# A change to a kernel

A Trainium2 kernel in raw Bass. Each change is traced through the code before it is run; then its result is given, and at the end why.

## The inputs

The reference program's inputs, by name, type and shape:

~~~text
x: float32 [6250, 256]
src: int32 [100000]
dst: int32 [100000]
edge_attr_64: float32 [100000, 64]
edge_type_6: int32 [100000]
edge_weight: float32 [100000]
node_type_3: int32 [6250]
L0_gnn_ln_g: float32 [256]
L0_gnn_ln_b: float32 [256]
L0_gnn_Wq: float32 [256, 256]
L0_gnn_bq: float32 [256]
L0_gnn_Wk: float32 [256, 256]
L0_gnn_bk: float32 [256]
L0_gnn_Wv: float32 [256, 256]
L0_gnn_bv: float32 [256]
L0_gnn_Wo: float32 [256, 256]
L0_gnn_bo: float32 [256]
L0_gnn_Wdk: float32 [256, 64]
L0_gnn_bdk: float32 [256]
L0_gnn_Wdv: float32 [256, 64]
L0_gnn_bdv: float32 [256]
L1_gnn_Wk: float32 [3, 256, 256]
L1_gnn_bk: float32 [3, 256]
L1_gnn_Wq: float32 [3, 256, 256]
L1_gnn_bq: float32 [3, 256]
L1_gnn_Wv: float32 [3, 256, 256]
L1_gnn_bv: float32 [3, 256]
L1_gnn_Wa: float32 [3, 256, 256]
L1_gnn_ba: float32 [3, 256]
L1_gnn_rel_pri: float32 [6, 4]
L1_gnn_rel_att: float32 [6, 4, 64, 64]
L1_gnn_rel_msg: float32 [6, 4, 64, 64]
L1_gnn_skip: float32 [3]
L1_gnn_ln_g: float32 [3, 256]
L1_gnn_ln_b: float32 [3, 256]
~~~

## The kernel

This version passes the check below. Parts that the changes do not touch are left out, as marked.

~~~python
from contextlib import ExitStack
import numpy as np
import concourse.bass as bass
from concourse import mybir
F32 = mybir.dt.float32
F32R = mybir.dt.float32r
BF16 = mybir.dt.bfloat16
I32 = mybir.dt.int32
ALU = mybir.AluOpType
ACT = mybir.ActivationFunctionType
AX = mybir.AxisListType.X
ds = bass.ds
P = 128
N, E, D, R = 6250, 100000, 256, 64
TYPES, RELS, HEADS = 3, 6, 4
DK = D // HEADS
# ... lines 17 to 31 left out
T0, T1 = 4, 3
CH0, CH1 = T0 * P, T1 * P
U = 8
# ... lines 35 to 37 left out
PARTS = 3
Q_ROW = PARTS * D + 2
# ... lines 40 to 46 left out
    def slot(self, depth):
        return self.off % depth
# ... lines 49 to 59 left out
def wait(eng, sem, item, lag=0, per=1, extra=0):
    value = item.count(lag, per, extra)
    if not (isinstance(value, int) and value <= 0):
        eng.wait_ge(sem, value)
# ... lines 64 to 70 left out
def run_stages(eng, n, stages, unroll):
    most = max(lag for lag, _ in stages)
# ... lines 73 to 87 left out
def run_chunks(eng, steps, stages):
    most = max(lag for lag, _ in stages)
    for s in range(2 * U):
        for lag, f in stages:
            if s >= lag:
                f(Item(s // U, s % U - lag, U))
    with eng.Fori(2, steps) as i:
        for u in range(U):
            for lag, f in stages:
                f(Item(i, u - lag, U))
    for e in range(most):
        for lag, f in stages:
            if e < lag:
                f(Item(steps, e - lag, U))
def halves(ap):
    return ap.rearrange("(c p) n -> p c n", p=P)
def build(nc, x, rec, edge_feat_t, node_type, w0, out):
    with ExitStack() as top:
# ... lines 106 to 123 left out
        acc_d = dram("acc1_table", [(SUBS + 1) * SEG, HEADS * (DK + 1)])
# ... lines 125 to 132 left out
        before = nc.snapshot_sems()
# ... lines 134 to 138 left out
        c.update(w1=w1, w1_loaded=w1_loaded)
# ... lines 140 to 145 left out
def prepare(nc, c):
# ... lines 147 to 149 left out
    with ExitStack() as ctx:
        def sb(name, shape, dt=F32):
            return ctx.enter_context(nc.sbuf_tensor(name, shape, dt))
# ... lines 153 to 201 left out
        filled = sem("prep_filled")
# ... lines 203 to 213 left out
        with nc.Block() as block:
            @block.sync
            def _(sp):
# ... lines 217 to 237 left out
            def _(pool):
# ... lines 239 to 246 left out
            def _(act):
                act.wait_ge(clipped, 1)
                act.wait_ge(filled, 1)
# ... lines 250 to 252 left out
            def _(pe):
# ... lines 254 to 278 left out
            def _(dve):
# ... lines 280 to 284 left out
                dve.memset(half_pi[:], float(np.pi) / 2).then_inc(filled, 1)
# ... lines 286 to 397 left out
                m0, m1 = CH0 // MINI, CH1 // MINI
# ... lines 399 to 411 left out
def nodes_0(nc, c):
# ... lines 413 to 415 left out
    with ExitStack() as ctx:
        def sb(name, shape, dt=F32):
            return ctx.enter_context(nc.sbuf_tensor(name, shape, dt))
        def ps(name, shape):
            return ctx.enter_context(nc.psum_tensor(name, shape, F32))
# ... lines 421 to 438 left out
        xnT_p = [ps(f"xnT_p{k}", [P, HALF, GROUP]) for k in range(2)]
        q_p = [ps(f"q_p{k}", [GROUP, D]) for k in range(2)]
        kv_p = [ps(f"kv_p{k}", [GROUP, 2 * D]) for k in range(2)]
# ... lines 442 to 455 left out
        with nc.Block() as block:
            @block.sync
            def _(sp):
# ... lines 459 to 486 left out
            def _(pool):
# ... lines 488 to 503 left out
            def _(act):
# ... lines 505 to 533 left out
                def first_part(it):
# ... lines 535 to 538 left out
                    act.copy(q_parts[k][0:GROUP, 0:D], q[k][:]).then_inc(q_first, 1)
                def second_part(it):
                    k = it.slot(4)
                    wait(act, q_left, it)
                    act.copy(q_parts[k][0:GROUP, D:2 * D], q_rest[k][:]).then_inc(q_second, 1)
# ... lines 544 to 546 left out
            def _(dve):
                def node_of(k):
                    return q_parts[k][:, PARTS * D:Q_ROW].bitcast(F32)
# ... lines 550 to 607 left out
            def _(pe):
# ... lines 609 to 629 left out
def edges_0(nc, c):
    sem, sems = c["sem"], c["sems"]
    w0 = c["w0"]
    with ExitStack() as ctx:
        def sb(name, shape, dt=F32):
            return ctx.enter_context(nc.sbuf_tensor(name, shape, dt))
        def ps(name, shape):
            return ctx.enter_context(nc.psum_tensor(name, shape, F32))
        LAST = 96
# ... lines 639 to 646 left out
        ones = sb("edge_ones", [LAST + 1 - R, CH0])
# ... lines 648 to 660 left out
        gates_p = [ps(f"gates_p{t}", [P, 2 * D]) for t in range(T0)]
        qe_p = ps("qe_p", [P, T0, D])
        hotT_p = ps("hotT_p", [GROUP, T0, P])
        sum_p = ps("sum_p", [GROUP, 2, D])
        w_loaded, filled = sem("w_edge_loaded"), sem("edge0_filled")
# ... lines 666 to 675 left out
        LOADS = 3
        def first_of(s):
            return q_blk[s][:, PARTS * D:Q_ROW].bitcast(F32)
        with nc.Block() as block:
            @block.sync
            def _(sp):
                sp.wait_ge(filled, 1)
# ... lines 683 to 685 left out
                steps = chunk_steps(sp, c["steps0"])
# ... lines 687 to 728 left out
                run_chunks(sp, steps, ((0, load), (5, store)))
                sp.wait_ge(stored, Item(steps, -1, U).count(per=16))
# ... lines 731 to 733 left out
            def _(pool):
                steps = chunk_steps(pool, c["steps0"])
                def gather(it):
                    k = it.slot(U)
                    wait_slot(pool, loaded, it, LOADS)
# ... lines 739 to 754 left out
                run_chunks(pool, steps, ((1, split_rest), (0, gather)))
            @block.scalar
            def _(act):
                steps = chunk_steps(act, c["steps0"])
                def split_lead(it):
                    k, s = it.slot(2), it.slot(U)
                    wait_slot(act, loaded, it, LOADS)
                    wait(act, gates_summed, it, 2, per=T0)
                    act.copy(parts[k][0:R, :], feat[s][:]).then_inc(lead_ready, 1)
                    act.copy(lead[k][0:R, :], feat[s][:]).then_inc(lead_ready, 1)
                def hot_out(it):
# ... lines 766 to 768 left out
                    act.copy(hotT[k][:], hotT_p[:]).then_inc(hotT_ready, 1)
# ... lines 770 to 780 left out
                run_chunks(act, steps, ((1, hot_out), (0, split_lead), (2, attn_silu), (1, gates_silu)))
            @block.vector
            def _(dve):
                dve.memset(w_raw[R:LAST + 1, :], 0.0).then_inc(filled, 1)
                dve.memset(ones[:], 1.0).then_inc(filled, 1)
                for k in range(U):
                    dve.memset(total[k][:], 0.0).then_inc(filled, 1)
                dve.wait_ge(filled, U + 2)
                for k in range(2):
                    dve.tensor_copy(lead[k][R:LAST + 1, :], ones[:])
# ... lines 791 to 799 left out
                steps = chunk_steps(dve, c["steps0"])
                def locate(it):
                    k, s = it.slot(2), it.slot(U)
                    wait_slot(dve, loaded, it, LOADS)
# ... lines 804 to 816 left out
                def q_times_k(it):
# ... lines 818 to 820 left out
                    dve.tensor_tensor(qk[k][:], qe_p[:], kv[s][:, :, 0:D], ALU.mult).then_inc(qk_ready, 1)
# ... lines 822 to 850 left out
                run_chunks(dve, steps, ((2, q_times_k), (0, locate), (2, scores), (0, one_hot), (2, weights),
                                        (3, add_total), (2, messages)))
            @block.tensor
            def _(pe):
                pe.wait_ge(w_ready, 1)
                steps = chunk_steps(pe, c["steps0"])
# ... lines 857 to 871 left out
                def q_of_edges(it):
# ... lines 873 to 875 left out
                    for t in range(T0):
                        for j in range(PARTS):
                            ins = pe.matmul(qe_p[:, t, :], hotT[k][:, t, :], q_blk[s][0:GROUP, j * D:(j + 1) * D],
                                            start=j == 0, stop=j == PARTS - 1)
# ... lines 880 to 888 left out
                run_chunks(pe, steps, ((3, sum_messages), (1, q_of_edges), (1, edge_gates), (0, turn)))
def nodes_1(nc, c):
# ... lines 891 to 894 left out
    with ExitStack() as ctx:
        def sb(name, shape, dt=F32):
            return ctx.enter_context(nc.sbuf_tensor(name, shape, dt))
        def ps(name, shape):
            return ctx.enter_context(nc.psum_tensor(name, shape, F32))
# ... lines 900 to 921 left out
        agg_p = ps("agg_out_p", [P, 2, D])
        hT_p = ps("hT_p", [P, HALF, P])
        kv_p = ps("kv1_p", [P, 2 * D])
        q_p = ps("q1_p", [P, 2, D])
        PAIRS = RELS // 2
        rel_p = [ps(f"rel_p{k}", [P, 2, D]) for k in range(PAIRS)]
# ... lines 928 to 943 left out
        def rounds(eng, sem_list, it, depth, per=16):
# ... lines 945 to 949 left out
        with nc.Block() as block:
            @block.sync
            def _(sp):
# ... lines 953 to 983 left out
            def _(pool):
# ... lines 985 to 1013 left out
            def _(act):
                act.copy(w_lead[:], w_raw[:]).then_inc(w_lead_ready, 1)
                act.wait_ge(scaled, RELS * HALF)
                act.copy(a_lead[:], a_raw[:]).then_inc(w_lead_ready, 1)
                def agg_out(it):
# ... lines 1019 to 1021 left out
                    act.copy(aggT[k][:], aggT_p).then_inc(aggT_ready, 1)
# ... lines 1023 to 1033 left out
                def h_lead(it):
# ... lines 1035 to 1037 left out
                    act.copy(hT_lead[k][:], hT_p[:]).then_inc(hT_lead_ready, 1)
                def q_lead(it):
# ... lines 1040 to 1042 left out
                    act.copy(qT_lead[k][:], qT_p).then_inc(qT_lead_ready, 1)
                def rel_out(it):
# ... lines 1045 to 1047 left out
                    for pair in range(1, PAIRS):
                        ins = act.copy(qrel[k][:, 2 * pair * D:2 * (pair + 1) * D],
# ... lines 1050 to 1053 left out
            def _(dve):
# ... lines 1055 to 1109 left out
                    wait(dve, qT_lead_ready, it)
                    wait(dve, rel_summed, it, 2)
                    dve.tensor_tensor(qT_rest[k][:], qT_p, qT_lead[k][:], ALU.subtract).then_inc(qT_split, 1)
                def rel_out(it):
                    k = it.slot(2)
                    wait(dve, rel_summed, it)
                    rounds(dve, rel_stored, it, 2)
                    dve.tensor_copy(qrel[k][:, 0:2 * D], rel_p[0][:].rearrange("n r d -> n (r d)")).then_inc(rel_dve, 1)
                run_stages(dve, BATCHES, ((6, q_rest), (2, residual), (3, scale), (4, h_rest), (5, kvq_out),
                                          (7, rel_out)), UN)
            @block.tensor
            def _(pe):
                kind = pe.alloc_register("weight_kind")
                def turn_agg(it):
                    k = it.slot(UN)
                    wait_slot(pe, gathered, it)
                    wait(pe, x1_ready, it, 1)
                    for j in range(HALF):
                        ins = pe.transpose(aggT_p[:, j, :], agg_xh[k][:, j * P:(j + 1) * P], c["ident"][:])
                    ins.then_inc(aggT_turned, 1)
                def out_project(it):
                    k = it.slot(2)
                    wait(pe, aggT_ready, it)
                    for j in range(HALF):
                        ins = pe.matmul(agg_p[:, 1, :], aggT[k][:, j, :], w_o[:, j, :],
                                        start=j == 0, stop=j == HALF - 1)
                    ins.then_inc(out_summed, 1)
                def turn_h(it):
                    k = it.slot(UN)
                    wait(pe, h1_ready, it)
                    wait(pe, hT_split, it, 1)
                    for j in range(HALF):
                        ins = pe.transpose(hT_p[:, j, :], h1[k][:, j * P:(j + 1) * P], c["ident"][:])
                    ins.then_inc(hT_turned, 1)
                def project(it):
                    k = it.slot(2)
                    pe.reg_load(kind, c["type_of"][0:1, ds(it.index, 1)])
                    t = pe.snap(kind, min_val=0, max_val=TYPES - 1)
                    wait(pe, hT_split, it)
                    if isinstance(it.i, int) and it.index == 0:
                        pe.wait_ge(w_ready, 2)
                    def sum_parts(dst, cols):
                        for a in range(HALF):
                            lead, rest = hT_lead[k][:, a, :], hT_rest[k][:, a, :]
                            row = ds(t * HALF + a, 1)
                            pe.matmul(dst, lead, w_lead[:, row, cols], start=a == 0, stop=False)
                            pe.matmul(dst, lead, w_rest[:, row, cols], start=False, stop=False)
                            ins = pe.matmul(dst, rest, w_lead[:, row, cols], start=False, stop=a == HALF - 1)
                        return ins
                    wait(pe, kv_ready, it, 1)
                    sum_parts(kv_p[:], slice(0, 2 * D)).then_inc(kv_summed, 1)
                    wait(pe, qT_split, it, 1)
                    sum_parts(q_p[:, 0, :], slice(2 * D, 3 * D)).then_inc(q_summed, 1)
                def turn_q(it):
                    wait(pe, q_ready, it)
                    for j in range(HALF):
                        ins = pe.transpose(qT_p[:, j, :], q[it.slot(2)][:, j * P:(j + 1) * P], c["ident"][:])
                    ins.then_inc(qT_turned, 1)
                def relate(it):
                    k = it.slot(2)
                    wait(pe, qT_split, it)
                    wait(pe, rel_act, it, 1)
                    wait(pe, rel_dve, it, 1)
                    for pair in range(PAIRS):
                        rels = slice(2 * pair, 2 * pair + 2)
                        for a in range(HALF):
                            dst = rel_p[pair][:, :, a * P:(a + 1) * P]
                            pe.matmul(dst, qT_lead[k][:, a, :], a_lead[:, a, rels, :], start=True, stop=False)
                            pe.matmul(dst, qT_lead[k][:, a, :], a_rest[:, a, rels, :], start=False, stop=False)
                            ins = pe.matmul(dst, qT_rest[k][:, a, :], a_lead[:, a, rels, :], start=False, stop=True)
                    ins.then_inc(rel_summed, 1)
                run_stages(pe, BATCHES, ((6, turn_q), (2, out_project), (4, turn_h), (5, project), (1, turn_agg),
                                         (7, relate)), UN)
def edges_1(nc, c):
    sem, sems = c["sem"], c["sems"]
    w0 = c["w0"]
    with ExitStack() as ctx:
        def sb(name, shape, dt=F32):
            return ctx.enter_context(nc.sbuf_tensor(name, shape, dt))
        def ps(name, shape, dt=F32):
# ... lines 1190 to 1195 stand in the diff
        par = [sb(f"par1{k}", [P, 3]) for k in range(U)]
        kv = [sb(f"kv1c{k}", [P, T1, 2 * D]) for k in range(U)]
        dist = [sb(f"dist{k}", [SEG, CH1]) for k in range(2)]
        mask = [sb(f"mask{k}", [SEG, CH1]) for k in range(4)]
        local = [sb(f"local1{k}", [P, T1]) for k in range(2)]
        hot = [sb(f"hot1{k}", [P, T1, SEG]) for k in range(U)]
        hotT = [sb(f"hotT1{k}", [SEG, CH1]) for k in range(4)]
        qk = [sb(f"qk1{k}", [P, T1, HEADS, DK]) for k in range(2)]
        score = [sb(f"score{k}", [P, T1, HEADS]) for k in range(4)]
        rest = [[sb(f"score_rest{k}{j}", [P, T1, HEADS]) for j in range(PARTS - 1)] for k in range(2)]
        parts = [sb(f"score_parts{k}", [P, T1, PARTS, HEADS], BF16) for k in range(2)]
        partsT = [sb(f"score_partsT{k}", [PARTS * HEADS, CH1], BF16) for k in range(2)]
        junk = [sb(f"masked_scores{k}", [SEG, HEADS, CH1]) for k in range(2)]
        top = [sb(f"top{k}", [SEG, HEADS]) for k in range(U)]
        old = [sb(f"old{k}", [SEG, HEADS]) for k in range(U)]
        peak = [sb(f"peak{k}", [SEG, HEADS]) for k in range(U)]
        drop = [sb(f"drop{k}", [SEG, HEADS]) for k in range(U)]
        fade = [sb(f"fade{k}", [SEG, HEADS]) for k in range(U)]
        diff = [sb(f"diff{k}", [P, T1, HEADS]) for k in range(2)]
        capped = [sb(f"capped{k}", [P, T1, HEADS]) for k in range(2)]
        wv = [sb(f"wv{k}", [P, T1, HEADS, DK + 1]) for k in range(2)]
        faded = [sb(f"faded{k}", [SEG, HEADS, DK + 1]) for k in range(2)]
# ... lines 1218 to 1224 stand in the diff
        loaded, gathered = sems("edge1_loaded", U), sems("kv1_gathered", U)
        dist_ready, mask_ready, local_ready, hot_ready, hotT_ready = sem("dist1"), sem("mask1"), sem("local1"), sem("hot1"), sem("hotT1")
        qe_ready, qk_ready, score_ready = sem("qe1"), sem("qk1"), sem("score1")
        split_ready = sem("score_split")
        partsT_turned, partsT_ready, spread_ready = sem("partsT_turned"), sem("partsT_ready"), sem("score_spread")
        top_ready, old_ready, peak_ready, drop_ready = sem("top_ready"), sem("old_ready"), sem("peak_ready"), sem("drop_ready")
        of_edge_ready, diff_ready, capped_ready = sem("peak_of_edge"), sem("diff_ready"), sem("capped_ready")
# ... lines 1232 to 1238 stand in the diff
                sp.dma_start(spread_head[:], w0["spread_head"]).then_inc(const_loaded, 16)
                steps = chunk_steps(sp, c["steps1"])
                blk, k_in, first, n, at, row, later, done = (sp.alloc_register(name + "1") for name in (
                    "blk", "k_in", "first", "n", "at", "row", "later", "done"))
                used = [sp.alloc_register(f"used1{k}") for k in range(U)]
                sp.reg_mov(blk, 0)
                sp.reg_mov(k_in, 0)
                def load(it):
                    k = it.slot(U)
                    b = sp.snap(blk, min_val=0, max_val=SUBS)
                    sp.reg_load((first, n), c["runs1"][0:1, ds(b, 1), :])
                    sp.reg_mul(at, k_in, CH1 // MINI)
                    sp.reg_add(at, at, first)
                    sp.reg_mul(at, at, MINI)
                    edge = sp.snap(at, min_val=0, max_val=EP - CH1)
                    sp.reg_alu(row, blk, SUBS - 1, ALU.min)
                    sub = sp.snap(row, min_val=0, max_val=SUBS - 1)
                    sp.reg_alu(later, k_in, 1, ALU.min)
                    flag = sp.snap(later, min_val=0, max_val=1)
                    wait(sp, acc_ready, it, U)
                    sp.sem_inc(held, 1)
                    sp.dma_start(rec[k][:], c["rec_d"][ds(edge, CH1), :].rearrange("(p t) f -> p t f", t=T1)
                                 ).then_inc(loaded[k], 16)
                    sp.dma_start(qrel[k][:], c["qrel_d"][ds(sub * SEG, SEG), :]).then_inc(loaded[k], 16)
                    sp.dma_start(key[k][:], c["key_d"][:, ds(edge, CH1)].to_broadcast([SEG, CH1])
                                 ).then_inc(loaded[k], 16)
                    sp.dma_start(par[k][:], w0["par1"][ds(flag * P, P), ds(sub * 3, 3)]).then_inc(loaded[k], 16)
                    sp.reg_mov(used[k], blk)
                    sp.reg_add(k_in, k_in, 1)
                    sp.reg_alu(done, k_in, n, ALU.is_ge)
                    sp.reg_add(blk, blk, done)
                    sp.reg_alu(blk, blk, SUBS, ALU.min)
                    sp.reg_alu(done, 1, done, ALU.subtract)
                    sp.reg_mul(k_in, k_in, done)
                def store(it):
                    k = it.slot(U)
                    b = sp.snap(used[k], min_val=0, max_val=SUBS)
                    wait(sp, acc_ready, it)
                    sp.sem_inc(held, 1)
                    wait(sp, stored, it, 1, per=16)
                    sp.sem_inc(held, 1)
                    sp.dma_start(c["acc_d"][ds(b * SEG, SEG), :], acc[k][:].rearrange("s h e -> s (h e)")
                                 ).then_inc(stored, 16)
                run_chunks(sp, steps, ((0, load), (6, store)))
                sp.wait_ge(stored, Item(steps, -1, U).count(per=16))
# ... lines 1284 to 1290 stand in the diff
                    wait(pool, summed, it, U)
                    pool.sem_inc(held, 1)
                    for t in range(T1):
                        ins = pool.tensor_scalar(hot[it.slot(U)][:, t, :], c["iota"][:],
                                                 local[it.slot(2)][:, t:t + 1], None, ALU.is_equal)
                    ins.then_inc(hot_ready, 1)
                def gather(it):
                    k = it.slot(U)
                    wait_slot(pool, loaded, it, LOADS)
                    pool.sem_inc(held, 1)
                    wait(pool, wv_ready, it, U)
                    pool.sem_inc(held, 1)
                    for t in range(T1):
                        pool.indirect_dma_start(
                            kv[k][:, t, :], None, c["kv1_d"],
                            bass.IndirectOffsetOnAxis(ap=rec[k][:, t, 0:1].bitcast(I32), axis=0)
                        ).then_inc(gathered[k], 16)
                def fade_acc(it):
                    s, last = it.slot(U), it.prev().slot(U)
                    hold(pool, held, fade_ready, it.count())
                    wait(pool, acc_ready, it, 1)
                    pool.sem_inc(held, 1)
                    pool.tensor_tensor(faded[it.slot(2)][:], acc[last][:], fade[s][:].rearrange(
                        "s (h o) -> s h o", o=1).to_broadcast([SEG, HEADS, DK + 1]), ALU.mult).then_inc(faded_ready, 1)
                run_chunks(pool, steps, ((5, fade_acc), (1, one_hot), (0, gather)))
            @block.scalar
            def _(act):
                steps = chunk_steps(act, c["steps1"])
                def distances(it):
                    s = it.slot(U)
                    wait_slot(act, loaded, it, LOADS)
                    wait(act, hotT_ready, it, 2)
                    act.activation(dist[it.slot(2)][:].rearrange("s (t p) -> s t p", p=P),
                                   key[s][:].rearrange("s (p t) -> s t p", t=T1), ACT.Abs,
                                   bias=par[s][0:SEG, 0:1]).then_inc(dist_ready, 1)
                def transposed_hot(it):
                    wait(act, dist_ready, it)
                    wait(act, of_edge_ready, it, 4)
                    wait(act, mask_ready, it, 4)
                    act.activation(hotT[it.slot(4)][:], dist[it.slot(2)][:], ACT.Relu, bias=c["one"][0:SEG, :],
                                   scale=-1.0).then_inc(hotT_ready, 1)
                def masks(it):
                    k = it.slot(4)
                    wait(act, hotT_ready, it)
                    wait(act, top_ready, it, 4, per=HEADS)
                    act.activation(mask[k][:], hotT[k][:], ACT.Identity, bias=c["minus_big"][0:SEG, :],
                                   scale=BIG).then_inc(mask_ready, 1)
                def weights(it):
                    k, s = it.slot(2), it.slot(U)
                    wait(act, capped_ready, it)
                    wait(act, summed, it, 2)
                    act.activation(wv[k][:, :, :, DK], capped[k][:], ACT.Exp).then_inc(weight_ready, 1)
                    wait(act, drop_ready, it)
                    wait(act, faded_ready, it, U)
                    act.activation(fade[s][:], drop[s][:], ACT.Exp).then_inc(fade_ready, 1)
                    wait(act, weight_ready, it)
                    wait_slot(act, gathered, it, T1)
                    for t in range(T1):
                        for h in range(HEADS):
                            ins = act.activation(wv[k][:, t, h, 0:DK], kv[s][:, t, D + h * DK:D + (h + 1) * DK],
                                                 ACT.Copy, scale=wv[k][:, t, h, DK:DK + 1])
                    ins.then_inc(wv_ready, 1)
# ... lines 1353 to 1367 stand in the diff
                    wait_slot(dve, loaded, it, LOADS)
                    wait(dve, hot_ready, it, 2)
                    dve.tensor_scalar(local[it.slot(2)][:], rec[s][:, :, 2], par[s][:, 1:2], None,
                                      ALU.subtract).then_inc(local_ready, 1)
                def q_times_k(it):
                    k, s = it.slot(2), it.slot(U)
                    wait(dve, qe_ready, it)
                    wait_slot(dve, gathered, it, T1)
                    wait(dve, score_ready, it, 2)
                    dve.tensor_tensor(qk[k][:].rearrange("p t h e -> p t (h e)"), qe_p[:, 0:T1, :], kv[s][:, :, 0:D],
                                      ALU.mult).then_inc(qk_ready, 1)
                def scores(it):
                    wait(dve, qk_ready, it)
                    wait(dve, diff_ready, it, 4)
                    dve.tensor_reduce(score[it.slot(4)][:], qk[it.slot(2)][:], AX, ALU.add).then_inc(score_ready, 1)
                def lead_part(j):
                    def f(it):
                        k = it.slot(2)
                        if j == 0:
                            wait(dve, score_ready, it)
                            wait(dve, partsT_turned, it, 2)
                        else:
                            dve.wait_ge(split_ready, it.count(1, 4, 2 * j))
                        src = score[it.slot(4)] if j == 0 else rest[k][j - 1]
                        dve.tensor_copy(parts[k][:, :, j, :], src[:]).then_inc(split_ready, 1)
                    return f
                def rest_part(j):
                    def f(it):
                        k = it.slot(2)
                        dve.wait_ge(split_ready, it.count(1, 4, 2 * j + 1))
                        src = score[it.slot(4)] if j == 0 else rest[k][j - 1]
                        if j == 0:
                            dve.tensor_tensor(rest[k][0][:], src[:], parts[k][:, :, j, :],
                                              ALU.subtract).then_inc(split_ready, 1)
                        else:
                            dve.tensor_tensor(parts[k][:, :, j + 1, :], src[:], parts[k][:, :, j, :],
                                              ALU.subtract).then_inc(split_ready, 1)
                    return f
                def maxima(h):
                    def f(it):
                        k, s = it.slot(2), it.slot(U)
                        if h == 0:
                            wait(dve, spread_ready, it)
                            dve.sem_inc(held, 1)
                            wait(dve, mask_ready, it)
                            dve.sem_inc(held, 1)
                            wait(dve, top_ready, it, 2, per=HEADS)
                            dve.sem_inc(held, 1)
                            wait(dve, peak_ready, it, U)
                            dve.sem_inc(held, 1)
                        dve.tensor_tensor_reduce(junk[k][:, h, :], score_p[:, h, :], mask[it.slot(4)][:], 1.0, -BIG,
                                                 ALU.add, ALU.max, top[s][:, h:h + 1]).then_inc(top_ready, 1)
                    return f
                def old_peak(it):
                    s = it.slot(U)
                    wait(dve, drop_ready, it, U)
                    wait(dve, peak_ready, it, 1)
                    dve.tensor_scalar(old[s][:], peak[it.prev().slot(U)][:], par[s][0:SEG, 2:3], None,
                                      ALU.add).then_inc(old_ready, 1)
                def new_peak(it):
                    s = it.slot(U)
                    wait(dve, old_ready, it)
                    wait(dve, top_ready, it, per=HEADS)
                    wait(dve, of_edge_ready, it, U)
                    dve.scalar_tensor_tensor(peak[s][:], top[s][:], FLOOR, old[s][:], ALU.max,
                                             ALU.max).then_inc(peak_ready, 1)
                def peak_drop(it):
                    s = it.slot(U)
                    wait(dve, peak_ready, it)
                    wait(dve, fade_ready, it, U)
                    dve.tensor_tensor(drop[s][:], old[s][:], peak[s][:], ALU.subtract).then_inc(drop_ready, 1)
                def below_peak(it):
                    wait(dve, of_edge_ready, it)
                    wait(dve, capped_ready, it, 2)
                    dve.tensor_tensor(diff[it.slot(2)][:], score[it.slot(4)][:], peak_p[:],
                                      ALU.subtract).then_inc(diff_ready, 1)
                def cap(it):
                    wait(dve, diff_ready, it)
                    wait(dve, weight_ready, it, 2)
                    dve.tensor_scalar(capped[it.slot(2)][:], diff[it.slot(2)][:], 0.0, None,
                                      ALU.min).then_inc(capped_ready, 1)
                def add_acc(it):
                    wait(dve, summed, it)
                    wait(dve, faded_ready, it)
                    wait(dve, stored, it, U, per=16)
                    dve.tensor_tensor(acc[it.slot(U)][:], faded[it.slot(2)][:], sum_p[:], ALU.add).then_inc(acc_ready, 1)
                run_chunks(dve, steps, ((2, q_times_k), (4, below_peak), (2, scores), (4, cap), (0, locate),
                                        (3, maxima(0)), (2, lead_part(0)), (3, maxima(1)), (2, rest_part(0)),
                                        (3, maxima(2)), (2, lead_part(1)), (3, maxima(3)), (2, rest_part(1)),
                                        (3, old_peak), (5, add_acc), (3, new_peak), (3, peak_drop)))
# ... lines 1458 to 1464 stand in the diff
                    wait(pe, hotT_ready, it)
                    wait(pe, qk_ready, it, 1)
# ... lines 1467 to 1472 stand in the diff
                    wait(pe, partsT_ready, it, 1)
                    for t in range(T1):
                        ins = pe.transpose(partsT_p[:, t * P:(t + 1) * P],
                                           parts[k][:, t].rearrange("p j h -> p (j h)"), identity[:])
                    ins.then_inc(partsT_turned, 1)
                def spread(it):
                    k = it.slot(2)
                    wait(pe, partsT_ready, it)
                    wait(pe, top_ready, it, 1, per=HEADS)
                    for h in range(HEADS):
                        for t in range(T1):
                            cols = slice(t * P, (t + 1) * P)
                            ins = pe.matmul(score_p[:, h, cols], spread_head[:, h, :], partsT[k][:, cols],
                                            start=True, stop=True)
                    ins.then_inc(spread_ready, 1)
                def peaks_of_edges(it):
                    k = it.slot(4)
                    wait(pe, peak_ready, it)
                    wait(pe, diff_ready, it, 1)
                    for t in range(T1):
                        ins = pe.matmul(peak_p[:, t, :], hotT[k][:, t * P:(t + 1) * P], peak[it.slot(U)][:],
                                        start=True, stop=True)
                    ins.then_inc(of_edge_ready, 1)
                def sum_values(it):
                    k, s = it.slot(2), it.slot(U)
                    wait(pe, wv_ready, it)
                    wait(pe, hot_ready, it)
                    wait(pe, acc_ready, it, 1)
                    for t in range(T1):
# ... lines 1502 to 1508 stand in the diff
    w0 = c["w0"]
    UN = 4
    KINDS = TYPES * HALF
    ROW = HEADS * (DK + 1)
    with ExitStack() as ctx:
        def sb(name, shape, dt=F32):
            return ctx.enter_context(nc.sbuf_tensor(name, shape, dt))
        def ps(name, shape):
            return ctx.enter_context(nc.psum_tensor(name, shape, F32))
        m_rel = sb("m_rel", [P, RELS, HALF, P])
        w_raw, w_a = sb("w_a_raw", [P, KINDS, D]), sb("w_a", [P, KINDS, D])
        typed = sb("typed", [P, TYPES, 3 * D])
        skip, gain, keep_h = sb("skip", [P, TYPES]), sb("gain", [P, TYPES]), sb("keep_h", [P, TYPES])
        who_in = [sb(f"who_in_o{k}", [P, 2], I32) for k in range(UN)]
        who_out = [sb(f"who_out_o{k}", [P, 2], I32) for k in range(UN)]
        acc = [sb(f"acc_in{k}", [P, RELS * ROW]) for k in range(UN)]
        x1h1 = [sb(f"x1h1_o{k}", [P, 2 * D]) for k in range(UN)]
        x1, h1 = [t[:, 0:D] for t in x1h1], [t[:, D:2 * D] for t in x1h1]
        stay = [sb(f"stay{k}", [P, 1]) for k in range(UN)]
        base = [sb(f"base{k}", [P, D]) for k in range(UN)]
        other = [sb(f"other{k}", [P, D]) for k in range(UN)]
        under = [sb(f"under{k}", [P, D]) for k in range(UN)]
        mass = [sb(f"mass_o{k}", [P, RELS * HEADS]) for k in range(2)]
        inv = [sb(f"inv{k}", [P, RELS * HEADS]) for k in range(2)]
        here = [sb(f"here{k}", [P, RELS]) for k in range(2)]
        count = [sb(f"count{k}", [P, 1]) for k in range(UN)]
        most = [sb(f"count_or_one{k}", [P, 1]) for k in range(UN)]
        per_rel = [sb(f"per_rel{k}", [P, 1]) for k in range(UN)]
        present = [sb(f"present{k}", [P, 1]) for k in range(UN)]
        absent = [sb(f"absent{k}", [P, 1]) for k in range(UN)]
        mean = [sb(f"mean{k}", [P, RELS, D]) for k in range(2)]
        meanT = [sb(f"meanT{k}", [P, RELS, HALF, P]) for k in range(2)]
        tT = [sb(f"tT{k}", [P, HALF, P]) for k in range(2)]
        mixed = [sb(f"mixed{k}", [P, D]) for k in range(UN)]
        stat = [sb(f"stat_o{k}", [P, 6]) for k in range(UN)]
        mv = [sb(f"mv_o{k}", [P, 2]) for k in range(UN)]
        std = [sb(f"std_o{k}", [P, 1]) for k in range(UN)]
        rstd = [sb(f"rstd_o{k}", [P, 1]) for k in range(UN)]
        rstd_here = [sb(f"rstd_here{k}", [P, 1]) for k in range(UN)]
        shift = [sb(f"shift_o{k}", [P, 1]) for k in range(UN)]
        normed = [sb(f"normed{k}", [P, D]) for k in range(UN)]
        res = [sb(f"res{k}", [P, D]) for k in range(UN)]
        PAIRS = RELS // 2
        meanT_p = [ps(f"meanT_p{k}", [P, 2, HALF, P]) for k in range(PAIRS)]
        tT_p = ps("tT_p", [P, HALF, P])
        trans_p = ps("trans_p", [P, D])
        w_loaded, gain_ready, w_ready = sem("w_out_loaded"), sem("gain_ready"), sem("w_out_ready")
        who_in_loaded, who_out_loaded = sems("who_in_o_loaded", UN), sems("who_out_o_loaded", UN)
        x_loaded, gathered = sems("x1h1_loaded", UN), sems("acc_gathered", UN)
        mass_ready, inv_ready, here_ready, count_ready = sem("mass_o"), sem("inv_o"), sem("here_o"), sem("count_o")
        most_ready, per_rel_ready, present_ready = sem("most_o"), sem("per_rel"), sem("present_o")
        mean_ready, meanT_turned, meanT_ready = sem("mean_o"), sem("meanT_turned"), sem("meanT_ready")
        tT_summed, tT_ready, trans_summed = sem("tT_summed"), sem("tT_ready"), sem("trans_summed")
        stay_ready, base_ready, other_ready, under_ready = sem("stay_o"), sem("base_o"), sem("other_o"), sem("under_o")
        mixed_ready, stat_ready, var_ready, std_ready = sem("mixed_o"), sem("stat_o"), sem("var_o"), sem("std_o")
        rstd_ready, here_scaled, shift_ready, normed_ready = sem("rstd_o"), sem("rstd_here"), sem("shift_o"), sem("normed_o")
        scaled_ready, res_ready = sem("scaled_o"), sem("res_o")
        stored, held = sems("out_stored", UN), sem("out_held")
        WEIGHTS = 4
        acc_rows = c["acc_d"].rearrange("(n r) f -> n (r f)", r=RELS)[0:NP, :]
        def rounds(eng, sem_list, it):
            if not (isinstance(it.i, int) and it.index < UN):
                eng.wait_ge(sem_list[it.slot(UN)], it.round(0) * 16)
        def of_heads(k):
            return acc[k][:].rearrange("n (m e) -> n m e", e=DK + 1)
        def type_of(eng, reg, it):
            eng.reg_load(reg, c["type_of"][0:1, ds(it.index, 1)])
            return eng.snap(reg, min_val=0, max_val=TYPES - 1)
        with nc.Block() as block:
            @block.sync
            def _(sp):
                for dst, src in ((m_rel[:], w0["m_rel"]), (w_raw[:], w0["w_a"].rearrange("(a p) n -> p a n", p=P)),
                                 (typed[:].rearrange("p t n -> p (t n)"),
                                  w0["typed"].rearrange("t (o n) -> o (t n)", o=1).to_broadcast([P, TYPES * 3 * D])),
                                 (skip[:], w0["skip"].to_broadcast([P, TYPES]))):
                    sp.dma_start(dst, src).then_inc(w_loaded, 16)
                def load_in(it):
                    k = it.slot(UN)
                    rows = ds(it.index * P, P)
                    rounds(sp, gathered, it)
# ... lines 1589 to 1606 left out
            def _(pool):
# ... lines 1608 to 1644 left out
            def _(act):
                act.wait_ge(w_loaded, 16 * WEIGHTS)
                act.activation(gain[:], skip[:], ACT.Sigmoid).then_inc(gain_ready, 1)
                def mean_out(it):
                    k = it.slot(2)
                    wait(act, tT_summed, it, 2)
                    for pair in range(PAIRS):
                        act.wait_ge(meanT_turned, it.count(1, PAIRS, pair + 1))
                        act.copy(meanT[k][:, 2 * pair:2 * pair + 2], meanT_p[pair][:]).then_inc(meanT_ready, 1)
                def sum_out(it):
# ... lines 1655 to 1657 left out
                    act.copy(tT[k][:], tT_p[:]).then_inc(tT_ready, 1)
# ... lines 1659 to 1671 left out
            def _(dve):
# ... lines 1673 to 1683 left out
                def masses(it):
# ... lines 1685 to 1690 left out
                    dve.tensor_scalar(here[k][:], of_heads(s)[:, ::HEADS, DK], 0.5, None, ALU.is_gt).then_inc(here_ready, 1)
# ... lines 1692 to 1699 left out
                def means(it):
# ... lines 1701 to 1704 left out
                    dve.tensor_tensor(mean[k][:].rearrange("n r (h e) -> n (r h) e", e=DK), of_heads(s)[:, :, 0:DK],
                                      inv[k][:].rearrange("n (m o) -> n m o", o=1).to_broadcast(
                                          [P, RELS * HEADS, DK]), ALU.mult).then_inc(mean_ready, 1)
# ... lines 1708 to 1793 left out
            def _(pe):
# ... lines 1795 to 1827 left out
def device_arrays(a):
# ... lines 1829 to 1835 left out
    rec[:, 0] = padded(f("src").astype(np.int32, copy=False), EP)
    rec[:, 1] = padded(f("dst").astype(np.int32, copy=False), EP, RELS * N)
    rec[:, 2] = padded(f("edge_type_6").astype(np.int32, copy=False), EP)
# ... lines 1839 to 1841 left out
    for h in range(HEADS):
# ... lines 1843 to 1851 left out
    spread_head = np.zeros((PARTS, HEADS, HEADS, SEG), np.float32)
    for h in range(HEADS):
        spread_head[:, h, h, :] = 1.0
    return {
# ... lines 1856 to 1858 left out
        "node_type": padded(f("node_type_3").astype(np.int32, copy=False), NP)[None, :],
# ... lines 1860 to 1869 left out
        "ahead": np.ascontiguousarray(np.stack([np.tri(GROUP, k=-1).T, np.ones((GROUP, GROUP))], 1).astype(np.float32)),
# ... lines 1871 to 1882 left out
        "spread_head": spread_head.reshape(PARTS * HEADS, HEADS, SEG).astype(mybir.dt.np(BF16)),
# ... lines 1884 to 1900 left out
~~~

## The check

Each version is built for the chip and then run in the instruction-level simulator with its race detector on. The run must end, and the outputs must be finite and agree with the reference within bounds. A version can fail by a data race, a semaphore race, a deadlock, NaN or inf, wrong values, a read of memory that it has not written, or a refusal by the build. The simulator fills memory that was never written with NaN and refuses most reads of bytes that still belong to an earlier tile.

## Change 1, to the kernel above

~~~diff
--- before.py
+++ after.py
@@ -1190,6 +1190,8 @@
             return ctx.enter_context(nc.psum_tensor(name, shape, dt))
         spread_head = sb("spread_head", [HEADS * PARTS, HEADS, SEG], BF16)
         identity = sb("ident_bf16", [P, P], BF16)
+        WARM = 6
+        ones = sb("warm_ones", [P, D], BF16)
         rec = [sb(f"rec1{k}", [P, T1, 4]) for k in range(U)]
         key = [sb(f"key{k}", [SEG, CH1]) for k in range(U)]
         qrel = [sb(f"qrel1{k}", [SEG, D]) for k in range(U)]
@@ -1218,7 +1220,8 @@
         acc = [sb(f"acc{k}", [SEG, HEADS, DK + 1]) for k in range(U)]
         qe_p = ps("qe1_p", [P, 4, D])
         score_p = ps("score_p", [SEG, HEADS, CH1])
-        partsT_p = ps("partsT_p", [PARTS * HEADS, CH1], BF16)
+        turn_p = ps("turn_p", [P, 4 * D], BF16)
+        partsT_p, warm_p = turn_p[0:PARTS * HEADS, 0:CH1], turn_p[:, 2 * D:4 * D].bitcast(F32)
         peak_p = ps("peak_p", [P, T1, HEADS])
         sum_p = ps("sum1_p", [SEG, HEADS, DK + 1])
         const_loaded, filled = sem("edge1_consts"), sem("edge1_filled")
@@ -1232,7 +1235,7 @@
         weight_ready, fade_ready, wv_ready = sem("weight1"), sem("fade_ready"), sem("wv_ready")
         summed, faded_ready, acc_ready = sem("wv_summed"), sem("faded_ready"), sem("acc_ready")
         stored, held = sem("acc_stored"), sem("edge1_held")
-        LOADS = 4
+        LOADS, FILLS = 4, U + 2
         with nc.Block() as block:
             @block.sync
             def _(sp):
@@ -1284,7 +1287,7 @@
                 sp.sem_inc(held, 1)
             @block.gpsimd
             def _(pool):
-                pool.wait_ge(filled, U + 1)
+                pool.wait_ge(filled, FILLS)
                 steps = chunk_steps(pool, c["steps1"])
                 def one_hot(it):
                     hold(pool, held, local_ready, it.count())
@@ -1353,15 +1356,16 @@
                 def partsT_out(it):
                     wait(act, partsT_turned, it)
                     wait(act, spread_ready, it, 2)
-                    act.copy(partsT[it.slot(2)][:], partsT_p[:]).then_inc(partsT_ready, 1)
+                    act.copy(partsT[it.slot(2)][:], partsT_p).then_inc(partsT_ready, 1)
                 run_chunks(act, steps, ((1, transposed_hot), (2, masks), (0, distances), (4, weights), (2, partsT_out)))
             @block.vector
             def _(dve):
                 for k in range(U):
                     dve.memset(peak[k][:], 0.0)
                     dve.memset(acc[k][:], 0.0).then_inc(filled, 1)
+                dve.memset(ones[:], 1.0).then_inc(filled, 1)
                 dve.tensor_copy(identity[:], c["ident"][:]).then_inc(filled, 1)
-                dve.wait_ge(filled, U + 1)
+                dve.wait_ge(filled, FILLS)
                 steps = chunk_steps(dve, c["steps1"])
                 def locate(it):
                     s = it.slot(U)
@@ -1458,7 +1462,7 @@
             @block.tensor
             def _(pe):
                 pe.wait_ge(const_loaded, 16)
-                pe.wait_ge(filled, U + 1)
+                pe.wait_ge(filled, FILLS)
                 steps = chunk_steps(pe, c["steps1"])
                 def q_of_edges(it):
                     k, s = it.slot(4), it.slot(U)
@@ -1467,6 +1471,10 @@
                     for t in range(T1):
                         ins = pe.matmul(qe_p[:, t, :], hotT[k][:, t * P:(t + 1) * P], qrel[s][:], start=True, stop=True)
                     ins.then_inc(qe_ready, 1)
+                def keep_warm(it):
+                    wait(pe, partsT_ready, it, 1)
+                    for _ in range(WARM):
+                        pe.matmul(warm_p, identity[:], ones[:], start=True, stop=True)
                 def turn_parts(it):
                     k = it.slot(2)
                     wait(pe, split_ready, it, per=4)
@@ -1502,7 +1510,7 @@
                         ins = pe.matmul(sum_p[:], hot[s][:, t, :], wv[k][:, t].rearrange("p h e -> p (h e)"),
                                         start=t == 0, stop=t == T1 - 1)
                     ins.then_inc(summed, 1)
-                run_chunks(pe, steps, ((5, sum_values), (1, q_of_edges), (2, turn_parts), (3, peaks_of_edges),
+                run_chunks(pe, steps, ((5, sum_values), (1, q_of_edges), (2, keep_warm), (2, turn_parts), (3, peaks_of_edges),
                                        (2, spread)))
 def nodes_out(nc, c):
     sem, sems = c["sem"], c["sems"]
~~~

### Trace

1. Hunks in order.
   - Lines 1190: new `WARM = 6` and SBUF `ones` `[P, D]` BF16, 512 bytes per partition.
   - Lines 1218: PSUM `partsT_p` `[12, 384]` BF16 becomes `turn_p` `[P, 1024]` BF16, with two views, `partsT_p` and `warm_p`.
   - Line 1232: new constant `FILLS = U + 2`.
   - Lines 1284, 1353, 1458: the Pool, DVE and PE waits on `filled` change to `FILLS`; DVE gains a memset of `ones`; `act.copy` reads `partsT_p` without `[:]`.
   - Lines 1467 and 1502: new PE stage `keep_warm`, lag 2, placed before `turn_parts`; it uses `partsT_ready`, `identity`, `ones` and `warm_p`.

2. SBUF growth is 512 bytes. The large printed tensors are `kv` 8×3×512×4 = 49152, `key` 12288, `junk` 12288, `hot` at most 12288, `qrel` 8192 and `acc` 8320. All tensors of this function come to about 137 KB, while the Trainium skill's SBUF page gives about 208 KiB usable. The persistent tensors held in `c` are left out, so the full total cannot be formed; the growth is small.

3. PSUM space. `qe_p` is 4×256×4 = 4096 bytes, two banks. `score_p` is 4×384×4 = 6144 bytes, three banks. `turn_p` is 1024×2 = 2048 bytes, exactly one bank. `peak_p` is 48 bytes and `sum_p` 4×65×4 = 1040 bytes, one bank each if padded. The sum is 2+3+1+1+1 = 8 banks, which is the size of PSUM. Packed without padding, `turn_p` would start at 10240, a bank boundary, and fill bytes 10240 to 12287. Either way it owns one bank.

4. The views. `partsT_p = turn_p[0:12, 0:384]` covers bytes 0 to 767 of the bank on partitions 0 to 11. `turn_p[:, 512:1024].bitcast(F32)` covers bytes 1024 to 2047, which is 256 fp32 columns on 128 partitions. The byte ranges are disjoint and the fp32 start is a multiple of 4. The same slice-then-bitcast form occurs in `q_blk[s][:, PARTS * D:Q_ROW].bitcast(F32)`. `partsT_p` is now an access pattern; `partsT_p[:, t * P:(t + 1) * P]` slices it further to `[12, 128]`, and `act.copy(partsT[...][:], partsT_p)` gets `[12, 384]`, the shape of `partsT`. No printed use of `partsT_p` is left unadapted.

5. Operands of the new matmul: `pe.matmul(warm_p, identity[:], ones[:], start=True, stop=True)`. The stationary operand is `[128, 128]` BF16, the moving operand `[128, 256]` BF16, the output `[128, 256]` fp32 of 1024 bytes inside one bank. K is 128 for both, the moving width is below 512, and the output is fp32 in PSUM, so the instruction is legal.

6. Who writes `ones` and `identity`, and do the counts on `filled` meet? DVE increments are U = 8 from the `acc` memsets, 1 from `dve.memset(ones[:], 1.0).then_inc(filled, 1)` and 1 from the `identity` copy: 10. `FILLS` is 8 + 2 = 10. Pool, DVE and PE all wait for 10, and the printed ACT and SP openings do not wait on it. A wait for the full total cannot be met by a subset of increments, so it covers every one of those writes. `ones` and `identity` are complete before PE's first warm matmul. A forgotten waiter at `U + 1` would be a risk; the three printed waits all changed.

7. Does a warm matmul collide with ACT in the shared bank? The Trainium skill's PSUM page says that a TensorE write and a ScalarE read in one bank and quadrant at once raise a collision even at disjoint columns. ACT reads quadrant 0 of the bank in `partsT_out`; `warm_p` covers all quadrants. So the order must be complete. The following steps test it.

8. First trips. At s = 2 PE runs `keep_warm(0)`: `wait(pe, partsT_ready, it, 1)` has a count of 0 and is skipped. No ACT read has been released, because `partsT_out(0)` waits for `partsT_turned` at 1, incremented by the last transpose of `turn_parts(0)`, later on PE. At s = 3 `keep_warm(1)` waits for `partsT_ready >= 1`, which is incremented by the ACT copy of item 0 on completion. The six matmuls thus start after that read ended. Then `turn_parts(1)` writes the transposes and increments `partsT_turned` to 2, releasing ACT's copy of item 1.

9. A middle trip, item 20: `keep_warm(20)` waits for `partsT_ready >= 20`, so copies 0 to 19 are done. Copy 20 needs `partsT_turned >= 21`, attached to a transpose that PE issues after the six matmuls. The PSUM and TensorE pages state that matmuls complete in program order and PSUM writes land in issue order, so the warm writes are finished when that increment fires. Could the next warm burst start before copy 20 ends? `keep_warm(21)` waits for 21, so no. The ACT read is bounded on both sides.

10. The tail. For `e = 0, 1` the epilogue runs the lag-2 stages for items `8*steps - 2` and `8*steps - 1` in the same order, `keep_warm` then `turn_parts`. No warm burst follows the last transpose, and the last copy feeds the chain to the final stores. Nothing writes the bank late.

11. Written bits. Each warm matmul has `start=True`, which clears the bits of the whole bank in four quadrants, `partsT_p` included. Does that spoil a live partial sum or the transposed values? The skill says only bits are cleared, not data, and a 1- or 2-byte transpose never accumulates. Live values are absent at that point anyway: item n-1 has been copied, and item n is not yet written. Nothing accumulates in this bank; `sum_p`, the only chain with `start=t == 0`, is in another one if padded, and in the packed layout begins past 12288. No loss results.

12. Successive warm matmuls overwrite the same 256 columns without a semaphore. Both are TensorE with K = 128, hence one full row tile, and land in issue order. The existing accumulation loops likewise issue consecutive writes to one region on the same engine. `warm_p` is never read, so its contents of 1.0 reach no output.

13. New waits and deadlock. Is `partsT_ready` at lag 1 a new dependency at an earlier place? The next stage on PE, `turn_parts`, already has `wait(pe, partsT_ready, it, 1)`, with no stage between. ACT's `partsT_out(n-1)` needs `partsT_turned` at n and `spread_ready` from item n-3; PE issued both in earlier rounds. So the wait is reachable and adds no edge to the graph that `turn_parts` did not have. `wait(pe, split_ready, it, per=4)` remains after it, and DVE's split needs `partsT_turned` only from two items back.

14. Side effects on neighbours: six matmuls of 256 columns delay PE, but every consumer is held by a semaphore rather than by time. The DVE memset stands among initial writes to other tensors. `identity` and `ones` are written once, before the loop, so PE's repeated reads meet no writer.

15. Forecast. No fault was found. The riskiest access is the warm write sharing a bank with ACT's read of `partsT_p`; it is closed by `wait(pe, partsT_ready, it, 1)` before the burst and by `partsT_turned` on the transposes after it. The residual risk is an unseen builder rule on the bitcast PSUM view or an unseen SBUF total. The version should pass.

Verdict before the run: it passes the check (chance of passing: 94 in 100).

### Result

The version passed the check. It also gave the right result on a Trainium2 chip.

## Why change 1 passed

A near version failed with a data race:

~~~text
PsumBankConflict: PSUM bank conflict (core 0): DVE READ(qe1_p) and the earlier PE WRITE(qe1_p) both use PSUM bank 1, partitions 0-31, and nothing orders them: the earlier instruction is PE instruction #8399 and engine DVE is only synchronized with PE instructions through #8393.
Prior Instruction I-14613 :  PE Matmult out=[dt.float32@qe1_p_set+768:[[1024, 128], [1, 256]]] in=[dt.bfloat16@warm_ones_set:[[256, 128], [1, 256]], dt.bfloat16@ident_bf16_set:[[128, 128], [1, 128]]] start_tensor_calc=True stop_tensor_calc=True tile_size=(128, 128) tile_position=(0, 0) 
[cut]
~~~

From that version to this one:

~~~diff
--- before.py
+++ after.py
@@ -1221,5 +1221,6 @@
         qe_p = ps("qe1_p", [P, 4, D])
         score_p = ps("score_p", [SEG, HEADS, CH1])
-        partsT_p = ps("partsT_p", [PARTS * HEADS, CH1], BF16)
+        turn_p = ps("turn_p", [P, 4 * D], BF16)
+        partsT_p, warm_p = turn_p[0:PARTS * HEADS, 0:CH1], turn_p[:, 2 * D:4 * D].bitcast(F32)
         peak_p = ps("peak_p", [P, T1, HEADS])
         sum_p = ps("sum1_p", [SEG, HEADS, DK + 1])
@@ -1356,5 +1357,5 @@
                     wait(act, partsT_turned, it)
                     wait(act, spread_ready, it, 2)
-                    act.copy(partsT[it.slot(2)][:], partsT_p[:]).then_inc(partsT_ready, 1)
+                    act.copy(partsT[it.slot(2)][:], partsT_p).then_inc(partsT_ready, 1)
                 run_chunks(act, steps, ((1, transposed_hot), (2, masks), (0, distances), (4, weights), (2, partsT_out)))
             @block.vector
@@ -1472,6 +1473,7 @@
                     ins.then_inc(qe_ready, 1)
                 def keep_warm(it):
+                    wait(pe, partsT_ready, it, 1)
                     for _ in range(WARM):
-                        pe.matmul(qe_p[:, T1, :], identity[:], ones[:], start=True, stop=True)
+                        pe.matmul(warm_p, identity[:], ones[:], start=True, stop=True)
                 def turn_parts(it):
                     k = it.slot(2)
@@ -1509,5 +1511,5 @@
                                         start=t == 0, stop=t == T1 - 1)
                     ins.then_inc(summed, 1)
-                run_chunks(pe, steps, ((5, sum_values), (1, q_of_edges), (0, keep_warm), (2, turn_parts), (3, peaks_of_edges),
+                run_chunks(pe, steps, ((5, sum_values), (1, q_of_edges), (2, keep_warm), (2, turn_parts), (3, peaks_of_edges),
                                        (2, spread)))
 def nodes_out(nc, c):
~~~

The easiest break is the bank shared by `warm_p` and `partsT_p`: the columns are disjoint, but ACT's copy of `partsT_p` and six PE writes on all four quadrants meet in one bank. The Trainium skill's PSUM page says disjoint columns do not prevent a collision, so ordering must.

`wait(pe, partsT_ready, it, 1)` in `keep_warm` holds burst n until copy n-1 has finished. Copy n waits for `partsT_turned`, carried by a transpose that PE issues after the burst. PSUM writes land in issue order, so the burst is over when that copy starts.

The near version wrote `qe_p[:, T1, :]`, fp32 columns 768 to 1023, in the bank that also holds columns 512 to 767. DVE reads those in `qe_p[:, 0:T1, :]`. `qe_ready` rides on the last matmul of `q_of_edges`, and the burst followed it with no wait and no increment. The message fits: DVE is synchronized through #8393, and the conflicting write is #8399, six later, equal to `WARM`. The deciding rule, bank conflict without ordering, comes from the message and the skill page. Moving the burst to its own half of `turn_p`, at lag 2 behind the wait, removes it.

The trace in hindsight. The cause of the pass was reached. Steps 7 to 9 decide it: step 7 raises the shared-bank question, and steps 8 and 9 bound ACT's read on both sides. Step 10 covers the tail. Recounted: `filled` reaches 8 + 1 + 1 = 10; `turn_p` is 2048 bytes, one bank; 4096 + 6144 = 10240 is a bank boundary; the function's SBUF tensors come to about 137,500 bytes. Step 8 rests on `Item.count`, whose body is left out, and step 2 on an unseen total. The result settles both residual doubts of step 15: the bitcast PSUM view builds and the space suffices. The clean chip run agrees with the trace.

To carry over. When filler matmuls are added to keep TensorE busy, find which other engine reads or writes any part of their PSUM bank in the quadrants they write, not only their columns, and check that the burst waits for the previous such access and that the next one waits on an increment carried by the burst's last matmul or by a matmul, transpose or drain issued after it, not by a trailing nop with no drain or covering wait before it.
